# A change to a kernel

A Trainium2 kernel in raw Bass. Each change is traced through the code before it is run; then its result is given, and at the end why.

## The inputs

The reference program's inputs, by name, type and shape:

~~~text
x: float32 [3125, 128]
src: int32 [53125]
dst: int32 [53125]
edge_weight: float32 [53125]
L0_gnn_Wl: float32 [4, 128, 128]
L0_gnn_bl: float32 [4, 128]
L0_gnn_Wr: float32 [4, 128, 128]
L0_gnn_ln_w: float32 [4, 128]
L0_gnn_ln_b: float32 [4, 128]
L1_gnn_W: float32 [128, 128]
L1_gnn_b: float32 [128]
L2_gnn_Wq: float32 [128, 128]
L2_gnn_Wk: float32 [128, 128]
L2_gnn_Wv: float32 [128, 128]
L2_gnn_Wo: float32 [128, 128]
L2_gnn_bo: float32 [128]
L2_gnn_bn1_g: float32 [128]
L2_gnn_bn1_b: float32 [128]
L2_gnn_bn2_g: float32 [128]
L2_gnn_bn2_b: float32 [128]
L2_gnn_W1: float32 [128, 256]
L2_gnn_b1: float32 [256]
L2_gnn_W2: float32 [256, 128]
L2_gnn_b2: float32 [128]
L3_gnn_W: float32 [128, 128]
L3_gnn_b: float32 [128]
~~~

## The kernel

This version passes the check below. Parts that the changes do not touch are left out, as marked.

~~~python
import numpy as np
import concourse.bass as bass
from concourse import mybir
from contextlib import ExitStack, contextmanager
fp32, fp16, bf16, i32 = mybir.dt.float32, mybir.dt.float16, mybir.dt.bfloat16, mybir.dt.int32
ALU = mybir.AluOpType
ACT = mybir.ActivationFunctionType
AX = mybir.AxisListType
N, E, C = 3125, 53125, 128
HEADS, HD = 8, 16
TILE = 125
NT = N // TILE
LANES = 128
CH = -(-E // LANES)
CHP = CH + 24
E_PAD = CH * LANES
ROWS, ROWG = 104, CH // 104
NO_NODE = 4000.0
WN = 5
NW = N // WN
WKEYS = WN * NT
WCODES = WN * N
WBLK = NW // TILE
BATCH = 4
NBATCH = -(-NW // BATCH)
OHR = 3
MAGIC = 12582912.0
FAR = 16777216.0
GWN = 25
GW = N // GWN
GKEYS = GWN * NT
SA = 13
GHALF = SA * GWN
BK = 5
GSTEPS = -(-CH // BK)
BLK = 500
NBLK = N // BLK
EPS = 1e-5
GRP = 4
NG = CH // GRP
VW = C + HEADS
W_Q, W_S = 128, 88
def group_start(g):
    return min(max(30 * g - 43, 0), N - W_Q)
def chunk_start(c):
    return min(max(30 * (c // GRP) + 8 * (c % GRP) - 35, 0), N - W_S)
for c_ in range(CH):
    assert group_start(c_ // GRP) <= chunk_start(c_) and chunk_start(c_) + W_S <= group_start(c_ // GRP) + W_Q
def chunk_pieces(c):
    s, e = chunk_start(c), chunk_start(c) + W_S
    cuts = sorted({s, e} | {b * BLK for b in range(1, NBLK + 1) if s < b * BLK < e})
    return [(lo // BLK, lo, hi) for lo, hi in zip(cuts, cuts[1:])]
FIRST_OF = [min(c for c in range(CH) if any(p[0] == b for p in chunk_pieces(c))) // GRP for b in range(NBLK + 1)]
LAST_OF = [max(c for c in range(CH) if any(p[0] == b for p in chunk_pieces(c))) // GRP for b in range(NBLK + 1)]
assert all(FIRST_OF[b + 2] > LAST_OF[b] + 5 for b in range(NBLK - 1))
SPILL = 15
SPRAY = (slice(0, 112), slice(112, TILE))
ALPHA_LN = 4096.0
LN_BOUND = 11.4
class Steps:
    def __init__(self, eng, sem):
        self.eng, self.sem, self.n, self.base = eng, sem, 0, 0
    def done(self, ins):
        ins.then_inc(self.sem, 1)
        self.n += 1
    def wait(self):
        self.eng.wait_ge(self.sem, self.base + self.n)
    def run(self, ins):
        self.done(ins)
        self.wait()
    @contextmanager
    def loop(self, count, per):
        n0, base0 = self.n, self.base
        with self.eng.Fori(0, count) as i:
            self.base = base0 + i * per
            yield i
            assert self.n - n0 == per, (self.n - n0, per)
        self.base = base0
        self.n = n0 + per * count
def load_registers(nc, engine, row, hi, in_range=None):
    _, vals = nc.values_load_multi_w_load_instructions(row, engines=[engine], min_val=0, max_val=hi,
                                                       skip_runtime_bounds_check_because=in_range)
    return vals
def build(nc, x, src, dst, Wl, bl, Wr, ln_w, ln_b, W1g, b1g, Wq, Wk, Wv, Wo, bo, bn1_g, bn1_b,
          bn2_g, bn2_b, W1, b1, W2, b2, W3g, b3g, out):
    ET = mybir.EngineType
    V, S, G, T = nc.vector, nc.scalar, nc.gpsimd, nc.tensor
    dram = lambda name, shape, dt: nc.dram_tensor(name, shape, dt, kind="Internal").ap()
# ... lines 89 to 99 left out
    with ctx:
        def sb(name, shape, dt, scope=ctx):
            return scope.enter_context(nc.sbuf_tensor(name, shape, dt))
        def sem(name):
            return ctx.enter_context(nc.semaphore(name))
        ps = [ctx.enter_context(nc.psum_tensor(f"bank{i}", [128, 512], fp32)) for i in range(8)]
# ... lines 106 to 118 left out
        def carve_early(shape, dt):
            lanes, dims = shape[0], shape[1:]
            n = int(np.prod(dims)) * (2 if dt == fp32 else 1)
            view = early[0:lanes, early_at[0]:early_at[0] + n]
            early_at[0] += n + n % 2
            assert early_at[0] <= NT * 2 * C
            view = view.bitcast(fp32) if dt == fp32 else view
            names = "abc"[:len(dims)]
            if len(dims) == 1:
                return view
            return view.rearrange(f"p ({' '.join(names)}) -> p {' '.join(names)}", **{k: d for k, d in zip(names, dims)})
# ... lines 130 to 138 left out
        with s1:
# ... lines 140 to 179 left out
            WT = t("WT", [128, 10, C], fp32)
# ... lines 181 to 213 left out
            FULL = (E - N3) // LANES
            REST = E - N3 - FULL * LANES
            CONSTS = 6
            SETUP_CONSTS = 10
            def load_rows(eng, rows, arr, signal):
                eng.dma_start(rows[:, 0:ROWG - 1, :],
                              arr[0:N3].rearrange("(t r p) -> r t p", r=ROWS, p=LANES)).then_inc(signal, 16)
                eng.wait_ge(rows_cleared, 1)
                eng.dma_start(rows[0:FULL, ROWG - 1, :],
                              arr[N3:N3 + FULL * LANES].rearrange("(r p) -> r p", p=LANES)).then_inc(signal, 16)
                eng.dma_start(rows[FULL:FULL + 1, ROWG - 1, 0:REST], arr[E - REST:E].unsqueeze(0)).then_inc(signal, 16)
            with nc.Block() as block:
# ... lines 226 to 351 left out
                    def select(j):
                        dve.wait_ge(got_in[j], 16)
                        st.run(V.tensor_scalar(got[:, j, :], got[:, j, :], start_code[:, j:j + 1], 2.0 * WCODES, ALU.subtract, ALU.min))
                        st.run(V.tensor_scalar(far[:, j, :], got[:, j, 0:LANES], 0.0, FAR, ALU.is_lt, ALU.mult))
                        st.run(V.tensor_tensor(far[:, j, :], far[:, j, :], got[:, j, 0:LANES], ALU.add))
                        V.scalar_tensor_tensor(sel[:, j, :], got[:, j, LANES:2 * LANES], -float(TILE), far[:, j, :],
                                               ALU.max, ALU.min).then_inc(sel_ready, 1)
                    def decode(cols, bank, hits):
                        st.run(V.tensor_scalar(dec[:, cols], bank, -float(TILE // 2), 1.0 / TILE, ALU.add, ALU.mult))
                        st.run(V.tensor_scalar(kint[:, cols], dec[:, cols], MAGIC, None, ALU.add))
                        st.run(V.tensor_scalar(kcol[:, cols], kint[:, cols], -MAGIC, None, ALU.add))
                        st.done(V.scalar_tensor_tensor(slcol[:, cols], kcol[:, cols], -float(TILE), bank, ALU.mult, ALU.add))
                        st.run(V.tensor_scalar(dec[:, cols], kcol[:, cols], 0.0, None, ALU.is_ge))
                        st.run(V.scalar_tensor_tensor(kint[:, cols], kcol[:, cols], float(WKEYS), dec[:, cols], ALU.is_lt, ALU.mult))
                        st.done(V.tensor_reduce(out=hits, in_=kint[:, cols], axis=AX.X, op=ALU.add))
# ... lines 367 to 401 left out
                def _(pe):
                    pe.wait_ge(setup_step, SETUP_CONSTS)
                    T.matmul(ps[3][0:TILE, 0:8], zeros_h[0:1, 0:TILE], zeros_h[0:1, 0:8], start=True, stop=False, skip_group_check=True)
                    for g in range(ROWG):
                        pe.wait_ge(ended_ready, g + 1)
                        for j in range(WBLK):
                            last = T.matmul(ps[3][0:TILE, j:j + 1], ended[:, g, j * TILE:(j + 1) * TILE], ones_h[0:ROWS, 0:1],
                                            start=False, stop=(g == ROWG - 1), skip_group_check=True)
                    last.then_inc(chunk0_counted, 1)
                    pe.wait_ge(src_f, 1)
# ... lines 412 to 424 left out
                    pe.wait_ge(edge_ok_ready, 1)
                    T.matmul(ps[3][:, 8:10], ones[:, :], edge_ok[:, 4:6], start=True, stop=True, skip_group_check=True
                             ).then_inc(edge_ok_summed, 1)
        counts_all = sb("counts_all", [128, NT * N + 3], fp16)
        counts = counts_all[0:TILE, 0:NT * N].rearrange("p (s d) -> p s d", s=NT)
        s2 = ExitStack()
        with s2:
# ... lines 432 to 461 left out
            def not_all_hit(engine):
                return load_registers(nc, engine, flags[0:1, 0:4], 2)[0]
            def banks(slot):
                return ps[2 * slot][0:TILE, 0:GHALF], ps[2 * slot + 1][0:TILE, 0:GKEYS - GHALF]
            def in_batch(n):
                return min(BATCH, NW - n * BATCH)
            PER_BLK = BLK // (BATCH * WN)
            DEG_LAG = 3
            def degree_blocks_after(n):
                return [b for b in range(NBLK + 1) if min(b * PER_BLK + PER_BLK - 1 + DEG_LAG, NBATCH - 1) == n
                        or (b == NBLK and n == NBATCH - 1)]
            def degree_width(b):
                return min(BLK, N - b * BLK)
            with nc.Block() as block:
                @block.sync
                def _(sp):
                    sp.dma_start(keyN[:, :], dstf_d).then_inc(lanes_in, 16)
                    sp.dma_start(slN[:, :].bitcast(i32), srcidx_d).then_inc(lanes_in, 16)
                    sp.wait_ge(lanes_in, 32)
                @block.gpsimd
                def _(pool):
                    G.iota(iota_k[:, :].rearrange("p (s d) -> p s d", d=GWN), pattern=[[1, NT], [NT, GWN]], base=0,
                           channel_multiplier=0, allow_small_or_imprecise_dtypes=True).then_inc(gen_consts, 1)
                    G.iota(win_off[:, :], pattern=[[-GKEYS, GW]], base=0, channel_multiplier=0,
                           allow_small_or_imprecise_dtypes=True).then_inc(gen_consts, 1)
# ... lines 487 to 491 left out
                    def x_low():
                        V.scalar_tensor_tensor(parts[0][:, :, 1, :], xf[:, :, :], alpha[0:TILE, 0:1], parts[0][:, :, 0, :],
                                               ALU.mult, ALU.subtract).then_inc(x_low_ready, 1)
# ... lines 495 to 531 left out
                def _(pe):
                    pe.wait_ge(ones_ready, 1)
                    def degrees(b):
                        if b >= 2:
                            pe.wait_ge(deg_copied, b - 1)
                        w = degree_width(b)
                        for s in range(NT):
                            last = T.matmul(ps[4 + b % 2][:, 0:w], ones_h[:, :], counts[:, s, b * BLK:b * BLK + w],
                                            start=(s == 0), stop=(s == NT - 1))
                        last.then_inc(deg_done, 1)
                    def window(w, slot):
                        a, b = banks(slot)
                        pe.wait_ge(window_free, w + 1)
                        for o in (a, b):
                            T.matmul(o, zeros[:, :], iota_k[:, 0:o.shape[1]], start=True, stop=False, skip_group_check=True)
                        with pe.Fori(0, GSTEPS) as i:
                            n = w * GSTEPS + i
                            for k in range(BK):
                                pe.wait_ge(pair_ready, n * BK + k + 2)
                                T.matmul(a, gen_sl[:, k, 0:TILE], gen_key[:, k, 0:GHALF], start=False, stop=False,
                                         skip_group_check=True)
                                T.matmul(b, gen_sl[:, k, 0:TILE], gen_key[:, k, GHALF:GKEYS], start=False,
                                         stop=False, skip_group_check=True).then_inc(pair_free, 1)
                        for o in (a, b):
                            last = T.matmul(o[:, 0:2], zeros[:, :], iota_k[:, 0:2], start=False, stop=True, skip_group_check=True)
                        last.then_inc(window_done, 1)
                    general = not_all_hit(ET.PE)
# ... lines 559 to 583 left out
                    def take_degrees(b):
                        act.wait_ge(x_low_ready, 1)
                        act.wait_ge(deg_done, b + 1)
                        w = degree_width(b)
                        S.copy(inv_deg[:, b * BLK:b * BLK + w], ps[4 + b % 2][:, 0:w]).then_inc(deg_copied, 1)
                    def evacuate(w, slot):
                        a, b = banks(slot)
                        act.wait_ge(window_done, w + 1)
                        cols = bass.ds(w * GWN, GWN)
                        S.copy(counts[:, 0:SA, cols], a.rearrange("p (s d) -> p s d", d=GWN))
                        S.copy(counts[:, SA:NT, cols], b.rearrange("p (s d) -> p s d", d=GWN)).then_inc(window_free, 1)
# ... lines 595 to 612 left out
        PER = {
# ... lines 614 to 622 left out
        KINDS = ["sage", "sage", "sage", "sage_res", "message", "final"]
        PIN = [0, 1, 0, 1, 0, 1]
        W_AGG = [0, 1, 2, 3, 8, 9]
        W_SELF = [4, 5, 6, 7, None, 9]
        SEMS = {name: sem(name) for name in PER["sage"]}
        FROM_ONE = ("agg_scaled", "y_free", "y_done", "xt_copied", "out_done")
        def at(name, l, b, k=0):
            before = sum((NBLK + 1) * PER[KINDS[m]][name] for m in range(l)) + (name in FROM_ONE)
            return before + k + b * PER[KINDS[l]][name]
        def wait_before_last(eng, name, l, b):
            if not (isinstance(b, int) and l == b == 0):
                eng.wait_ge(SEMS[name], at(name, l, b) - 1)
# ... lines 635 to 641 left out
            def pair(j):
                early(j * 2 + 1, q, second)
                late(j * 2, q, first)
                early(j * 2 + 2, q, first)
                late(j * 2 + 1, q, second)
# ... lines 647 to 659 left out
        def over_blocks(eng, body):
            with eng.Fori(0, NBLK) as b:
                body(b, BLK // TILE)
            body(NBLK, (N - NBLK * BLK) // TILE)
        BIAS_STEPS = 9
# ... lines 665 to 680 left out
        def layers(ls):
            sl = ExitStack()
            with sl:
# ... lines 684 to 708 left out
                LOADS = {"sage": 5, "sage_res": 5, "message": 2, "final": 3}
                loaded = lambda l: 16 * sum(LOADS[KINDS[m]] for m in ls if m <= l)
                w_S = lambda name: SEMS[name]
                with nc.Block() as block:
                    @block.tensor
                    def _(pe):
# ... lines 715 to 736 left out
                        def project(l, b, nt, p):
                            own = W_SELF[l] is not None
                            wait_before_last(pe, "y_free", l, b)
                            pe.wait_ge(layer_in, loaded(l))
                            if own:
                                pe.wait_ge(bias_step, BIAS_STEPS * (ls.index(l) + 1))
                                T.matmul(y_ps[p][0:TILE, 0:nt * C], ones3[:, :],
                                         bias_rows[:, 0:nt, :].rearrange("p j c -> p (j c)"), start=True, stop=False, skip_group_check=True)
                                pe.wait_ge(w_S("xt_copied"), at("xt_copied", l, b, 1))
                            pe.wait_ge(w_S("agg_scaled"), at("agg_scaled", l, b, 1))
                            for j in range(nt):
                                y = y_ps[p][0:TILE, j * C:(j + 1) * C]
                                cols = slice(j * TILE, (j + 1) * TILE)
                                if own:
                                    T.matmul(y, xt_sb[:, cols], wt[:, 1, :], start=False, stop=False, skip_group_check=True)
                                last = T.matmul(y, agg_sb[:, cols], wt[:, 0, :], start=not own, stop=True, skip_group_check=own)
                            last.then_inc(w_S("y_done"), 1)
                        def turn_out(b, nt):
                            pe.wait_ge(w_S("parts_ready"), at("parts_ready", 4, b, 1))
                            pe.wait_ge(w_S("xt_copied"), at("xt_copied", 4, 0))
                            if b >= 2:
                                pe.wait_ge(x2_stats, b - 1)
                            for j in range(nt):
                                for part in range(2):
                                    last = T.matmul(xt_ps[b % 2][:, j * TILE:(j + 1) * TILE], parts[1][:, b * q + j, part, :],
                                                    ident_a[0:TILE, 4, :], start=(part == 0), stop=(part == 1))
                            last.then_inc(x2_turned, 1)
                        def project_and_turn(l, b, nt, p):
                            project(l, b, nt, p)
                            if KINDS[l] == "message":
                                if b:
                                    turn_out(b - 1, q)
                                if b == NBLK:
                                    turn_out(b, nt)
# ... lines 771 to 779 left out
                        def take_own(l, b, nt, p):
                            if W_SELF[l] is not None:
                                w = nt * TILE
                                act.wait_ge(w_S("xt_done"), at("xt_done", l, b, 1))
                                act.wait_ge(w_S("y_done"), at("y_done", l, b))
                                S.copy(xt_sb[:, 0:w], xt_ps[p][:, 0:w]).then_inc(w_S("xt_copied"), 1)
# ... lines 786 to 789 left out
                            def std_of(k):
                                act.wait_ge(w_S("stats_ready"), at("stats_ready", l, b, k))
                                S.activation(std[:, 0:nt], mv[:, 0:nt, 1], ACT.Sqrt, bias=eps_t[0:TILE, 0:1]).then_inc(w_S("std_ready"), 1)
# ... lines 793 to 839 left out
                            def statistics(of, k):
                                for j in range(nt):
                                    last = V.bn_stats(stats[:, j, :], of(j))
                                st.run(last)
                                dve.sem_inc(stats_taken, 1)
                                for j in range(nt):
                                    last = V.bn_aggr(mv[:, j, :], stats[:, j, :])
                                last.then_inc(w_S("stats_ready"), 1)
                                dve.wait_ge(w_S("std_ready"), at("std_ready", l, b, k))
                                st.run(V.reciprocal(rstd[:, 0:nt], std[:, 0:nt]))
                            def normalize(of):
                                for j in range(nt):
                                    last = V.tensor_scalar(z[:, j, :], of(j), mv[:, j, 0:1], rstd[:, j:j + 1], ALU.subtract, ALU.mult)
                                return last
# ... lines 854 to 891 left out
                        def x2_statistics(b, nt):
                            dve.wait_ge(x2_turned, b + 1)
                            V.bn_stats(bst[:, b, :], xt_ps[b % 2][:, 0:nt * TILE]).then_inc(x2_stats, 1)
                        def finish_and_count(l, b, nt, p):
                            finish(l, b, nt, p)
                            if KINDS[l] == "message":
                                if b:
                                    x2_statistics(b - 1, q)
                                if b == NBLK:
                                    x2_statistics(b, nt)
# ... lines 902 to 960 left out
                                def body(b, nt):
                                    sp.wait_ge(w_S("parts_ready"), at("parts_ready", l, b))
                                    sp.dma_start(x0[:, 0:nt, :], x[bass.ds(b * BLK, nt * TILE), :].rearrange("(t p) c -> p t c", p=TILE)
                                                 ).then_inc(w_S("x0_in"), 16)
                                over_blocks(sp, body)
                            if KINDS[l] == "final":
                                def body(b, nt):
                                    sp.wait_ge(w_S("z_ready"), at("z_ready", l, b, 1))
                                    sp.dma_start(out[bass.ds(b * BLK, nt * TILE), :].rearrange("(t p) c -> p t c", p=TILE),
                                                 z[:, 0:nt, :]).then_inc(w_S("out_done"), 16)
# ... lines 971 to 974 left out
        def carve(shape, dt=fp32):
            lanes, dims = shape[0], shape[1:]
            n = 2 * int(np.prod(dims))
            view = counts_all[0:lanes, arena_at[0]:arena_at[0] + n].bitcast(dt)
            arena_at[0] += n + (-n) % 16
            assert arena_at[0] <= NT * N + 3
            names = "abcde"[:len(dims)]
            if len(dims) == 1:
                return view
            return view.rearrange(f"p ({' '.join(names)}) -> p {' '.join(names)}", **{k: d for k, d in zip(names, dims)})
# ... lines 985 to 988 left out
        def transposed(pe, out_ps, tiles, nt):
            for j in range(nt):
                for part in range(2):
                    last = T.matmul(out_ps[:, j * TILE:(j + 1) * TILE], x2[:, tiles + j, part, :], ident_a[0:TILE, 4, :],
                                    start=(part == 0), stop=(part == 1))
            return last
        def blocks():
            for b in range(NBLK + 1):
                yield b, b * BLK, min(BLK, N - b * BLK), b * (BLK // TILE), min(BLK, N - b * BLK) // TILE
        def column(ap):
            return ap.unsqueeze(1)
# ... lines 1000 to 1004 left out
        with s5:
            t = lambda name, shape, dt: sb(name, shape, dt, s5)
            RING, SETS, WINS = 6, 3, 4
            Q = carve([TILE, NT, C])
# ... lines 1009 to 1011 left out
            VA = [carve([LANES, GRP, VW]) for _ in range(SETS)]
# ... lines 1013 to 1022 left out
            row_no = t("row_no", [LANES, 1], fp32)
            zrow = t("zrow", [1, 512], fp16)
            head_of = t("head_of", [HEADS, HEADS, HD], fp32)
            idx = [t("idx0", [LANES, 2], i32)]
# ... lines 1027 to 1049 left out
            score_ready = sem("score_ready")
# ... lines 1051 to 1073 left out
            with s4:
# ... lines 1075 to 1089 left out
                def q_store(sp, b, d0, w, t0, nt, signal):
                    to = q_d[d0:d0 + w, :].rearrange("(t p) c -> p t c", p=TILE)
                    for rows in SPRAY:
                        sp.dma_start(to[rows], Q[rows, t0:t0 + nt, :]).then_inc(signal, 16)
                with nc.Block() as block:
# ... lines 1095 to 1111 left out
                    def _(pool):
                        G.iota(iota_n[:, :], pattern=[[1, TILE]], base=0, channel_multiplier=0,
                               allow_small_or_imprecise_dtypes=True).then_inc(pool_consts, 1)
                        G.iota(win_start[:, :], pattern=[[-TILE, NT]], base=0, channel_multiplier=0,
                               allow_small_or_imprecise_dtypes=True).then_inc(pool_consts, 1)
                        G.iota(row_no[:, :], pattern=[[0, 1]], base=0, channel_multiplier=1,
                               allow_small_or_imprecise_dtypes=True).then_inc(pool_consts, 1)
                        G.memset(zrow[:, :], 0.0).then_inc(pool_consts, 1)
                    @block.tensor
                    def _(pe):
# ... lines 1122 to 1156 left out
                    def _(act):
# ... lines 1158 to 1160 left out
                        def norm(i):
                            act.wait_ge(x2_turned, min(i, NBLK) + NBLK if i >= 2 else NBLK + 1)
                            if i >= 2:
                                act.wait_ge(qkv_done, first_tile[i - 1])
                            w = order[i][2]
                            S.activation(hn_T[i % 2][:, 0:w], ps[2 + i % 2][:, 0:w], ACT.Identity,
                                         scale=bcol[:, 4:5], bias=bcol[:, 5:6]).then_inc(hn_ready, 1)
                        norm(0)
                        for i, (b, d0, w, t0, nt) in enumerate(order):
# ... lines 1170 to 1173 left out
                            for j in range(nt):
                                n = first_tile[i] + j
                                act.wait_ge(qkv_done, n + 1)
                                S.copy(kv_out[i % 2][:, j, :], kv_ps[n % 3][0:TILE, 0:2 * C]).then_inc(kv_copied, 1)
            pick_ps, wv_ps, den_ps = ps[0:2], ps[2:4], ps[4:6]
            a_ps = [ps[7][:, 32 * i:32 * i + 32].rearrange("p (k h) -> p k h", h=HEADS) for i in range(2)]
            iota_ps = ps[6][:, 0:W_S]
            sums_ps = [ps[6][:, 256 + 32 * i:288 + 32 * i] for i in range(2)]
            every = list(blocks())
            LATER = 5
            def windows_spanned(engine):
                return load_registers(nc, engine, flags[0:1, 0:4], NT)[1]
            def finished(g, lag):
                return [o for o in every if LAST_OF[o[0]] + lag == g]
            def h2_tiles(out_ps, b, t0, nt):
                for j in range(nt):
                    o = out_ps[:, j * TILE:(j + 1) * TILE]
                    T.matmul(o, wo[:, :], wvn[:, j * TILE:(j + 1) * TILE], start=True, stop=False)
                    for part in range(2):
                        last = T.matmul(o, x2[:, t0 + j, part, :], ident_a[0:TILE, 4, :], start=False, stop=(part == 1))
                return last
            with nc.Block() as block:
                @block.sync
                def _(sp):
                    def load_window(n):
                        if n >= WINS:
                            sp.wait_ge(qe_done, n - WINS + 1)
                            sp.wait_ge(win_in[n % WINS], 32 * (n // WINS))
                        s = group_start(n)
                        sp.dma_start(rel_rows[n % WINS][:, :],
                                     rel_rows_d[n * GRP * LANES:(n + 1) * GRP * LANES].unsqueeze(0).to_broadcast([LANES, GRP * LANES])
                                     ).then_inc(win_in[n % WINS], 16)
                        sp.dma_start(q_win[n % WINS][:, :], q_d[s:s + W_Q, :]).then_inc(win_in[n % WINS], 16)
# ... lines 1207 to 1225 left out
                    wide = windows_spanned(ET.Pool)
                    def gather(out_rows, table_d, index, signal):
                        G.indirect_dma_start(out=out_rows, out_offset=None, in_=table_d,
                                             in_offset=bass.IndirectOffsetOnAxis(ap=index, axis=0)).then_inc(signal, 16)
                    with pool.If(wide <= 1):
                        for g in range(NG):
                            if g >= RING:
                                pool.wait_ge(va_ready, g - RING + 1)
                            for k in range(GRP):
                                c = g * GRP + k
                                gather(kv[:, g % RING, k, :], kv_d, srcidx[:, c:c + 1], kv_in[g % RING])
                    with pool.Else():
                        G.memset(acc[:, :, :], 0.0).then_inc(gen_clear, 1)
                        pool.wait_ge(oh_ready, 1)
                        pool.sem_inc(pool_waits, 1)
                        pool.wait_ge(q_out_done, 32 * NBLK)
                        pool.sem_inc(pool_waits, 1)
                        with pool.Fori(0, CH) as c:
                            pool.wait_ge(gen_added, c * NT + 1)
                            pool.sem_inc(pool_waits, 1)
                            G.tensor_copy(idx[0][:, 0:1], srcidx[:, bass.ds(c, 1)]).then_inc(gen_idx, 1)
                            G.tensor_copy(idx[0][:, 1:2], qidx[:, bass.ds(c, 1)]).then_inc(gen_idx, 1)
                            pool.wait_ge(gen_idx, c * 2 + 2)
                            pool.sem_inc(pool_waits, 1)
                            gather(kv[:, 0, 0, :], kv_d, idx[0][:, 0:1], gen_in)
                            gather(kv[:, 0, 1, 0:C], q_d, idx[0][:, 1:2], gen_in)
                @block.vector
                def _(dve):
                    wide = windows_spanned(ET.DVE)
                    dve.wait_ge(pool_consts, 4)
                    V.tensor_copy(iota_ps, iota_n[:, 0:W_S]).then_inc(att_consts, 1)
                    dve.sem_inc(gen_added, 1)
                    dve.wait_ge(att_consts, 1)
                    def turned_hot(n):
                        dve.wait_ge(win_in[n % WINS], 32 * (n // WINS + 1))
                        if n >= SETS:
                            dve.wait_ge(qe_done, n - SETS + 1)
                        V.tensor_scalar(ohT[n % SETS][:, :, :].rearrange("p k e -> p (k e)"), rel_rows[n % WINS][:, :], row_no[:, 0:1],
                                        None, ALU.is_equal).then_inc(ohT_ready, 1)
                    def one_hot(n):
                        if n >= SETS:
                            dve.wait_ge(seg_done, n - SETS + 1)
                        shape = [LANES, GRP, W_S]
                        V.tensor_tensor(oh32[n % SETS][:, :, :], iota_ps.unsqueeze(1).to_broadcast(shape),
                                        reldst[:, n * GRP:(n + 1) * GRP].unsqueeze(2).to_broadcast(shape),
                                        ALU.is_equal).then_inc(oh_ready, 1)
                    def add_b2():
                        dve.wait_ge(cols_in, 16 * 7)
                        V.tensor_tensor(bcol6[:, 7:8], bcol6[:, 7:8], bcol6[:, 10:11], ALU.add).then_inc(b2_added, 1)
                    def invert(b, w):
                        dve.wait_ge(den_copied, b + 1)
                        V.tensor_scalar(den_sb[:, 0:w], den_sb[:, 0:w], 1e-30, None, ALU.max).then_inc(den_clear, 1)
                        dve.wait_ge(den_clear, b + 1)
                        V.reciprocal(den_sb[:, 0:w], den_sb[:, 0:w]).then_inc(rden_ready, 1)
                    def divide(b, w):
                        dve.wait_ge(wide_done, b + 1)
                        V.tensor_tensor(wvn[:, 0:w], wvn[:, 0:w], den_ps[b % 2][:, 0:w], ALU.mult).then_inc(wvn_ready, 1)
                    def statistics(b, d0, w):
                        dve.wait_ge(h2_copied, b + 1)
                        V.bn_stats(bst2[:, b, :], h2T[:, d0:d0 + w]).then_inc(h2_stats, 1)
                    with dve.If(wide <= 1):
                        for n in range(SETS):
                            turned_hot(n)
                        for g in range(NG + LATER + 1):
                            if g < NG:
                                r = g % RING
                                dve.wait_ge(kv_in[r], (g // RING + 1) * 16 * GRP)
                                dve.wait_ge(qe_done, g + 1)
                                if g:
                                    dve.wait_ge(score_sum, g)
                                V.tensor_tensor(prod[:, :, :], kv[:, r, :, 0:C],
                                                pick_ps[g % 2][:, 0:GRP * C].rearrange("p (k c) -> p k c", k=GRP),
                                                ALU.mult).then_inc(prod_ready, 1)
                                dve.wait_ge(prod_ready, g + 1)
                                V.tensor_reduce(out=sums_ps[g % 2], in_=prod[:, :, :].rearrange("p k (h c) -> p (k h) c", h=HEADS),
                                                axis=AX.X, op=ALU.add).then_inc(score_sum, 1)
                                dve.wait_ge(score_sum, g + 1)
                                V.tensor_scalar(score[g % 2][:, :], sums_ps[g % 2], 5.0, -5.0, ALU.min, ALU.max).then_inc(score_ready, 1)
                                one_hot(g)
                                if g + SETS < NG:
                                    turned_hot(g + SETS)
                                dve.wait_ge(a_ready, g + 1)
                                V.tensor_tensor(VA[g % SETS][:, :, 0:C].rearrange("p k (h c) -> p k h c", h=HEADS),
                                                kv[:, r, :, C:2 * C].rearrange("p k (h c) -> p k h c", h=HEADS),
                                                a_ps[g % 2].unsqueeze(3).to_broadcast([LANES, GRP, HEADS, HD]),
                                                ALU.mult).then_inc(va_ready, 1)
                            if g == 2:
                                add_b2()
                            for b, d0, w, t0, nt in finished(g, 2):
                                invert(b, w)
                            for b, d0, w, t0, nt in finished(g, 3):
                                divide(b, w)
                            for b, d0, w, t0, nt in finished(g, 5):
                                statistics(b, d0, w)
                    with dve.Else():
                        add_b2()
                        st = Steps(dve, acc_step)
                        dve.wait_ge(gen_dst_in, 16)
                        st.run(V.tensor_scalar(qidx_f, dst_l, float(N - 1), None, ALU.min))
                        st.run(V.tensor_copy(qidx, qidx_f))
                        dve.wait_ge(gen_clear, 1)
                        dve.sem_inc(oh_ready, 1)
                        with dve.Fori(0, CH) as c:
                            dve.wait_ge(gen_in, (c + 1) * 32)
                            V.tensor_tensor(prod[:, 0, :], kv[:, 0, 0, 0:C], kv[:, 0, 1, 0:C], ALU.mult).then_inc(prod_ready, 1)
                            V.tensor_scalar(rel_all[:, :], win_start[:, :], dst_l[:, bass.ds(c, 1)], None, ALU.add)
                            dve.wait_ge(prod_ready, c + 1)
                            V.tensor_reduce(out=score[0][:, 0:HEADS], in_=prod[:, 0, :].rearrange("p (h c) -> p h c", h=HEADS),
                                            axis=AX.X, op=ALU.add).then_inc(score_sum, 1)
                            dve.wait_ge(score_sum, c + 1)
                            V.tensor_scalar(score[0][:, 0:HEADS], score[0][:, 0:HEADS], 5.0, -5.0, ALU.min, ALU.max).then_inc(score_ready, 1)
                            dve.wait_ge(a_ready, c + 1)
                            V.tensor_tensor(VA[0][:, 0, 0:C].rearrange("p (h c) -> p h c", h=HEADS),
                                            kv[:, 0, 0, C:2 * C].rearrange("p (h c) -> p h c", h=HEADS),
                                            VA[0][:, 0, C:VW].unsqueeze(2).to_broadcast([LANES, HEADS, HD]), ALU.mult)
                            with dve.Fori(0, NT) as w:
                                dve.wait_ge(gen_added, c * NT + w + 1)
                                V.tensor_scalar(gen_hot, iota_n[:, 0:TILE], rel_all[:, bass.ds(w, 1)], None,
                                                ALU.is_equal).then_inc(gen_oh, 1)
                                dve.wait_ge(seg_done, c * NT + w + 1)
                                V.tensor_tensor(acc[:, bass.ds(w, 1), :], acc[:, bass.ds(w, 1), :],
                                                ps[4][0:TILE, 0:VW].unsqueeze(1), ALU.add).then_inc(gen_added, 1)
                        dve.wait_ge(gen_added, CH * NT + 1)
                        st.run(V.tensor_scalar(rden[:, :, :], acc[:, 0:NT, C:VW], 1e-30, None, ALU.max))
                        st.run(V.reciprocal(rden[:, :, :], rden[:, :, :]))
                        for b, d0, w, t0, nt in every:
                            wv = acc[:, t0:t0 + nt, 0:C].rearrange("p t (h c) -> p t h c", h=HEADS)
                            V.tensor_tensor(wv, wv, rden[:, t0:t0 + nt, :].unsqueeze(3).to_broadcast([TILE, nt, HEADS, HD]),
                                            ALU.mult).then_inc(wvn_ready, 1)
                        for b, d0, w, t0, nt in every:
                            statistics(b, d0, w)
                    dve.wait_ge(h2_stats, NBLK + 1)
                @block.tensor
                def _(pe):
                    pe.wait_ge(att_consts, 1)
                    wide = windows_spanned(ET.PE)
                    def pick(n):
                        pe.wait_ge(ohT_ready, n + 1)
                        if n >= 2:
                            pe.wait_ge(prod_ready, n - 1)
                        for k in range(GRP):
                            last = T.matmul(pick_ps[n % 2][:, k * C:(k + 1) * C], ohT[n % SETS][:, k, :], q_win[n % WINS][:, :],
                                            start=True, stop=True)
                        last.then_inc(qe_done, 1)
                    def open_block(b):
                        if b >= 2:
                            pe.wait_ge(h2_copied, b - 1)
                        w = every[b][2]
                        T.matmul(wv_ps[b % 2][:, 0:w], zrow[0:1, 0:C], zrow[0:1, 0:w], start=True, stop=False, skip_group_check=True)
                        T.matmul(den_ps[b % 2][0:HEADS, 0:w], zrow[0:1, 0:HEADS], zrow[0:1, 0:w], start=True, stop=False,
                                 skip_group_check=True)
                    def close_block(b):
                        T.matmul(wv_ps[b % 2][:, 0:2], zrow[0:1, 0:C], zrow[0:1, 0:2], start=False, stop=True, skip_group_check=True)
                        T.matmul(den_ps[b % 2][0:HEADS, 0:2], zrow[0:1, 0:HEADS], zrow[0:1, 0:2], start=False, stop=True,
                                 skip_group_check=True).then_inc(blk_done, 1)
                    def sums(n):
                        pe.wait_ge(va_ready, n + 1)
                        for b in range(NBLK + 1):
                            if FIRST_OF[b] == n:
                                open_block(b)
                        for k in range(GRP):
                            s = chunk_start(n * GRP + k)
                            for lhs, banks_of, m in ((VA[n % SETS][:, k, 0:C], wv_ps, C), (VA[n % SETS][:, k, C:VW], den_ps, HEADS)):
                                for b, lo, hi in chunk_pieces(n * GRP + k):
                                    last = T.matmul(banks_of[b % 2][0:m, lo - b * BLK:hi - b * BLK], lhs,
                                                    oh32[n % SETS][:, k, lo - s:hi - s], start=False, stop=False, skip_group_check=True)
                        last.then_inc(seg_done, 1)
                        for b in range(NBLK + 1):
                            if LAST_OF[b] == n:
                                close_block(b)
                    def widen(b, w):
                        pe.wait_ge(rden_ready, b + 1)
                        T.matmul(den_ps[b % 2][:, 0:w], head_of[:, :, :].rearrange("p h c -> p (h c)"), den_sb[:, 0:w],
                                 start=True, stop=True, skip_group_check=True).then_inc(wide_done, 1)
                    def project(b, t0, nt):
                        pe.wait_ge(wvn_ready, b + 1)
                        pe.wait_ge(cols_in, 16 * 7)
                        h2_tiles(den_ps[b % 2], b, t0, nt).then_inc(h2_done, 1)
                    with pe.If(wide <= 1):
                        for n in range(2):
                            pick(n)
                        for g in range(NG + LATER):
                            if 1 <= g <= NG:
                                sums(g - 1)
                            for b, d0, w, t0, nt in finished(g, 3):
                                widen(b, w)
                            for b, d0, w, t0, nt in finished(g, 4):
                                project(b, t0, nt)
                            if g + 2 < NG:
                                pick(g + 2)
                    with pe.Else():
                        pe.sem_inc(qe_done, NG)
                        with pe.Fori(0, CH) as c:
                            with pe.Fori(0, NT) as w:
                                pe.wait_ge(gen_oh, c * NT + w + 1)
                                T.matmul(ps[4][0:TILE, 0:VW], gen_hot, VA[0][:, 0, :], start=True,
                                         stop=True).then_inc(seg_done, 1)
                        pe.wait_ge(cols_in, 16 * 7)
                        for b, d0, w, t0, nt in every:
                            pe.wait_ge(wvn_ready, b + 1)
                            if b >= 2:
                                pe.wait_ge(den_copied, b - 1)
                            for j in range(nt):
                                last = T.transpose(ps[b % 2][:, j * TILE:(j + 1) * TILE], acc[:, t0 + j, 0:C], ident[0:TILE, 0:TILE])
                            last.then_inc(blk_done, 1)
                            pe.wait_ge(den_copied, b + 1)
                            if b >= 2:
                                pe.wait_ge(h2_copied, b - 1)
                            h2_tiles(ps[2 + b % 2], b, t0, nt).then_inc(h2_done, 1)
                @block.scalar
                def _(act):
                    wide = windows_spanned(ET.Activation)
                    def take_den(b, w):
                        act.wait_ge(blk_done, b + 1)
                        if b:
                            act.wait_ge(h2_done, b)
                        S.copy(wvn[:, 0:w], wv_ps[b % 2][:, 0:w])
                        S.copy(den_sb[:, 0:w], den_ps[b % 2][0:HEADS, 0:w]).then_inc(den_copied, 1)
                    def take_h2(bank, b, d0, w):
                        act.wait_ge(b2_added, 1)
                        act.wait_ge(h2_done, b + 1)
                        S.activation(h2T[:, d0:d0 + w], bank[:, 0:w], ACT.Identity, bias=bcol6[:, 7:8]).then_inc(h2_copied, 1)
                    with act.If(wide <= 1):
                        for g in range(NG + LATER):
                            if g < NG:
                                act.wait_ge(score_ready, g + 1)
                                if g >= SETS:
                                    act.wait_ge(seg_done, g - SETS + 1)
                                by_head = score[g % 2][:, :].rearrange("p (k h) -> p k h", h=HEADS)
                                S.activation(a_ps[g % 2], by_head, ACT.Exp)
                                S.activation(VA[g % SETS][:, :, C:VW], by_head, ACT.Exp).then_inc(a_ready, 1)
                            for b, d0, w, t0, nt in finished(g, 1):
                                take_den(b, w)
                            for b, d0, w, t0, nt in finished(g, 4):
                                take_h2(den_ps[b % 2], b, d0, w)
                    with act.Else():
                        act.dma_start(dst_l, dstf_d[:, 0:CH]).then_inc(gen_dst_in, 16)
                        with act.Fori(0, CH) as c:
                            act.wait_ge(score_ready, c + 1)
                            S.activation(VA[0][:, 0, C:VW], score[0][:, 0:HEADS], ACT.Exp).then_inc(a_ready, 1)
                        for b, d0, w, t0, nt in every:
                            act.wait_ge(blk_done, b + 1)
                            if b:
                                act.wait_ge(h2_done, b)
                            S.copy(wvn[:, 0:w], ps[b % 2][:, 0:w]).then_inc(den_copied, 1)
                            take_h2(ps[2 + b % 2], b, d0, w)
        arena_at[0] = arena_mid
        s6 = ExitStack()
        with s6:
            t = lambda name, shape, dt: sb(name, shape, dt, s6)
            hn = shared[:, 0:BLK]
            hid = [t(f"hid{i}", [C, 2, BLK], fp32) for i in range(2)]
            arena_at[0] = (NT - 1) * N + 16 - (NT - 1) * N % 16
            u = [carve([TILE, BLK // TILE, C]) for _ in range(2)]
            bmv = t("bmv6", [C, 2], fp32)
            bcol = bcol6
            stats = t("stats6", [TILE, 4, 6], fp32)
            mv = t("mv6", [TILE, 4, 2], fp32)
            std = t("std6", [TILE, 4], fp32)
            rstd = t("rstd6", [TILE, 4], fp32)
            bn2_step = sem("bn2_step")
            bn2_var = sem("bn2_var")
            bn2_std = sem("bn2_std")
            bn2_ready = sem("bn2_ready")
            hn2_ready = sem("hn2_ready")
            hid_done = sem("hid_done")
            hid_copied = sem("hid_copied")
            ff_done = sem("ff_done")
            u_ready = sem("u_ready")
            u_stats = sem("u_stats")
            u_std = sem("u_std")
            u_normed = sem("u_normed")
            hi_ready = sem("hi_ready")
            u_step = sem("u_step")
            with nc.Block() as block:
                @block.sync
                def _(sp):
                    for rows in SPRAY:
                        sp.dma_start(counts_all[rows, SPILL * N:(NT - 1) * N],
                                     counts_d[rows, 0:(NT - 1 - SPILL) * N]).then_inc(counts_back, 16)
                @block.tensor
                def _(pe):
                    def hidden(b, w):
                        pe.wait_ge(hn2_ready, b + 1)
                        if b:
                            pe.wait_ge(hid_copied, b)
                        for j in range(2):
                            last = T.matmul(ps[4 + j][:, 0:w], w1[:, j * C:(j + 1) * C], hn[:, 0:w], start=True, stop=True)
                        last.then_inc(hid_done, 1)
                    every = list(blocks())
                    pe.wait_ge(ff_in, 32)
                    hidden(0, BLK)
                    for b, d0, w, t0, nt in every:
                        if b < NBLK:
                            hidden(b + 1, every[b + 1][2])
                        pe.wait_ge(hid_copied, b + 1)
                        if b >= 2:
                            pe.wait_ge(u_ready, b - 1)
                        for j in range(nt):
                            y = ps[6 + b % 2][0:TILE, j * C:(j + 1) * C]
                            cols = slice(j * TILE, (j + 1) * TILE)
                            T.matmul(y, hid[b % 2][:, 0, cols], w2[:, 0, :], start=True, stop=False)
                            T.matmul(y, hid[b % 2][:, 1, cols], w2[:, 1, :], start=False, stop=False)
                            last = T.matmul(y, h2T[:, d0 + j * TILE:d0 + (j + 1) * TILE], ident[:, :], start=False, stop=True)
                        last.then_inc(ff_done, 1)
                @block.scalar
                def _(act):
                    every = list(blocks())
                    act.wait_ge(bn2_var, 1)
                    S.activation(bcol[:, 2:3], bmv[:, 1:2], ACT.Sqrt, bias=eps_t[:, 0:1]).then_inc(bn2_std, 1)
                    act.wait_ge(bn2_ready, 1)
                    def norm(b, d0, w):
                        if b:
                            act.wait_ge(hid_done, b)
                        S.activation(hn[:, 0:w], h2T[:, d0:d0 + w], ACT.Identity, scale=bcol[:, 4:5],
                                     bias=bcol[:, 5:6]).then_inc(hn2_ready, 1)
                    def relu(b, w):
                        act.wait_ge(hid_done, b + 1)
                        if b >= 2:
                            act.wait_ge(ff_done, b - 1)
                        for j in range(2):
                            last = S.activation(hid[b % 2][:, j, 0:w], ps[4 + j][:, 0:w], ACT.Relu, bias=bcol[:, 8 + j:9 + j])
                        last.then_inc(hid_copied, 1)
                    norm(*every[0][:3])
                    relu(0, BLK)
                    norm(*every[1][:3])
                    def high_part(b, t0, nt):
                        act.wait_ge(u_normed, b + 1)
                        S.activation(x2[:, t0:t0 + nt, 0, :], u[b % 2][:, 0:nt, :], ACT.Copy, scale=ALPHA_LN).then_inc(hi_ready, 1)
                    for b, d0, w, t0, nt in every:
                        if b < NBLK:
# ... lines 1557 to 1575 left out
                    def low_part(b, t0, nt):
                        dve.wait_ge(hi_ready, b + 1)
                        u_st.run(V.scalar_tensor_tensor(x2[:, t0:t0 + nt, 1, :], u[b % 2][:, 0:nt, :], ALPHA_LN,
                                                       x2[:, t0:t0 + nt, 0, :], ALU.mult, ALU.subtract))
# ... lines 1580 to 1604 left out
_INS = ["x", "src", "dst", "L0_gnn_Wl", "L0_gnn_bl", "L0_gnn_Wr", "L0_gnn_ln_w", "L0_gnn_ln_b", "L1_gnn_W", "L1_gnn_b",
        "L2_gnn_Wq", "L2_gnn_Wk", "L2_gnn_Wv", "L2_gnn_Wo", "L2_gnn_bo", "L2_gnn_bn1_g", "L2_gnn_bn1_b",
        "L2_gnn_bn2_g", "L2_gnn_bn2_b", "L2_gnn_W1", "L2_gnn_b1", "L2_gnn_W2", "L2_gnn_b2", "L3_gnn_W", "L3_gnn_b"]
def kernel(**inputs):
    import concourse.bacc as bacc
    from concourse.bass_utils import run_bass_kernel_spmd
    nc = bacc.Bacc("TRN2", target_bir_lowering=False, num_devices=1)
    arrays, args = {}, []
    for name in _INS:
        a = np.ascontiguousarray(inputs[name])
        arrays[f"in_{name}"] = a
        args.append(nc.dram_tensor(f"in_{name}", a.shape, mybir.dt.from_np(a.dtype), kind="ExternalInput").ap())
    out = nc.dram_tensor("out", (N, C), fp32, kind="ExternalOutput").ap()
    build(nc, *args, out)
    return run_bass_kernel_spmd(nc, [arrays], core_ids=[0]).results[0]["out"]
~~~

## The check

Each version is built for the chip and then run in the instruction-level simulator with its race detector on. The run must end, and the outputs must be finite and agree with the reference within bounds. A version can fail by a data race, a semaphore race, a deadlock, NaN or inf, wrong values, a read of memory that it has not written, or a refusal by the build. The simulator fills memory that was never written with NaN and refuses most reads of bytes that still belong to an earlier tile.

## Change 1, to the kernel above

~~~diff
--- before.py
+++ after.py
@@ -1363,6 +1363,8 @@
                         pe.wait_ge(ohT_ready, n + 1)
                         if n >= 2:
                             pe.wait_ge(prod_ready, n - 1)
+                        for _ in range(9):
+                            T.matmul(pick_ps[n % 2][:, :], zrow[0:1, 0:C], zrow[0:1, :], start=True, stop=True)
                         for k in range(GRP):
                             last = T.matmul(pick_ps[n % 2][:, k * C:(k + 1) * C], ohT[n % SETS][:, k, :], q_win[n % WINS][:, :],
                                             start=True, stop=True)
~~~

### Trace

1. The single hunk is in `pick(n)` on the tensor engine. After the waits on `ohT_ready` and `prod_ready`, nine matmuls are added into `pick_ps[n % 2][:, :]` (banks `ps[0]`, `ps[1]`, shape [128, 512] fp32), with `zrow[0:1, 0:C]` as stationary operand and `zrow[0:1, :]` as moving operand, `start=True, stop=True`. No semaphore is incremented; no tag, shape or index changes elsewhere.

2. Operand legality. `zrow = t("zrow", [1, 512], fp16)`: the stationary slice is [1, 128], the moving operand [1, 512], both fp16, contraction 1. The output is 128 partitions by 512 fp32, which is 2048 bytes, exactly one bank. The Trainium skill's PSUM page allows one matmul output up to one 2 KiB bank, 512 columns. `open_block` already uses `zrow[0:1, 0:C]` with `zrow[0:1, 0:w]`, w up to 500; 512 is within the tile. The loop variable `_` shadows nothing used in `pick`; `k` and `last` are set afterwards. Legal.

3. Who writes `zrow` before the first read? `G.memset(zrow[:, :], 0.0).then_inc(pool_consts, 1)` covers all 512 columns, in the earlier block on gpsimd. In this block DVE does `dve.wait_ge(pool_consts, 4)`. The printed Pool instructions that increment it are `iota_n`, `win_start`, `row_no`, `zrow`: four, so 4 needs all of them. Then `V.tensor_copy(iota_ps, ...).then_inc(att_consts, 1)`, and PE begins with `pe.wait_ge(att_consts, 1)`. Is the memset ordered before `pick(0)`? Yes: memset, `pool_consts` 4, DVE copy, `att_consts` 1, PE. `ohT_ready`, issued by DVE after that wait, gives a second chain. The zeros are finite, so no NaN enters.

4. Earlier users of banks 0 and 1 when n = 0 and 1: those picks have no `prod_ready` wait. The original four matmuls cover `k * C:(k + 1) * C` for k = 0..3, columns 0 to 511, the same whole bank on all 128 partitions. The fills touch no byte the old writes did not. Earlier readers of these banks belong to the preceding block; the old first write sat at the same point after the same waits, so the access set against them is identical.

5. Middle trip, n = 7: bank `ps[1]`, last filled by pick(5), read by DVE's product at g = 5: `V.tensor_tensor(prod..., pick_ps[g % 2][:, 0:GRP * C]...).then_inc(prod_ready, 1)`. `pe.wait_ge(prod_ready, n - 1)` is 6, the sixth product, g = 5. The fills come after this wait, so the read is done. Could DVE read the bank while the fills run? Its g = 7 product waits `qe_done, g + 1` = 8, put on the last real matmul of pick(7). Matmuls complete in program order by the TensorE page, so the fills have landed by then.

6. Last trip, NG = 416 // 4 = 104, since CH = ceil(53125 / 128) = 416. pick(103) is called at g = 101; it waits `prod_ready` 102, product g = 101, same parity bank 1. The added work waits on nothing new, so no cycle arises; `qe_done` still counts one per pick.

7. Do the fills spoil values or the has_written bits? Each real matmul has `start=True`, which clears the bank's bits and overwrites its own 128 columns. The four real matmuls cover the bank without accumulation, so zeros are replaced everywhere. Does a clear reach another open group? A zero region is one bank; `wv_ps` is banks 2 and 3, `den_ps` 4 and 5. Open groups there are untouched.

8. Is an accumulation group left open by the fills or repeated writes refused? Each has `stop=True`, so it closes itself; the real ones then start anew. Write after write on one bank from PE is in order, since the page says PSUM writes land in issue order. Different row tiles are the exception there: the fill uses one contraction row at start partition 0, the real matmul 128 rows also from partition 0. The fill and the following real matmuls thus could be of different row extent in one bank. Is that a collision? `open_block` followed by `sums` makes the same pairing, 1-row then 128-row into `wv_ps`, and the row position begins at 0 in both, so they overlap rows rather than run as distinct row tiles.

9. The Else branch does not call `pick`. The left-out part of `scale`-like lines does not bear on banks 0 and 1 here.

10. Forecast: a pass. The riskiest new access is the whole-bank zero write against DVE's previous product read, closed by `pe.wait_ge(prod_ready, n - 1)`; the values are closed by the four `start=True` overwrites. The fills read as array-warming work that leaves the result unchanged.

Verdict before the run: it passes the check (chance of passing: 95 in 100).

### Result

The version passed the check. It also gave the right result on a Trainium2 chip.

## Why change 1 passed

A near version failed with a data race:

~~~text
PsumBankConflict: PSUM bank conflict (core 0): Activation WRITE(bank7) and the earlier PE WRITE(bank7) both use PSUM bank 7, partitions 0-31, and nothing orders them: the earlier instruction is PE instruction #3210 and engine Activation is only synchronized with PE instructions through #3192.
Prior Instruction I-12476 :  PE Matmult out=[dt.float32@bank7_set+64:[[512, 128], [1, 448]]] in=[dt.float16@zrow_set+64:[[512, 1], [1, 448]], dt.float16@zrow_set:[[512, 1], [1, 128]]] start_tensor_calc=True stop_tensor_calc=True tile_size=(32, 128) tile_position=(0, 0) 
[cut]
~~~

From that version to this one:

~~~diff
--- before.py
+++ after.py
@@ -1364,4 +1364,6 @@
                         if n >= 2:
                             pe.wait_ge(prod_ready, n - 1)
+                        for _ in range(9):
+                            T.matmul(pick_ps[n % 2][:, :], zrow[0:1, 0:C], zrow[0:1, :], start=True, stop=True)
                         for k in range(GRP):
                             last = T.matmul(pick_ps[n % 2][:, k * C:(k + 1) * C], ohT[n % SETS][:, k, :], q_win[n % WINS][:, :],
@@ -1394,7 +1396,4 @@
                             if LAST_OF[b] == n:
                                 close_block(b)
-                    def stay_busy():
-                        for _ in range(10):
-                            T.matmul(ps[7][:, 64:512], zrow[0:1, 0:C], zrow[0:1, 64:512], start=True, stop=True, skip_group_check=True)
                     def widen(b, w):
                         pe.wait_ge(rden_ready, b + 1)
@@ -1417,5 +1416,4 @@
                             if g + 2 < NG:
                                 pick(g + 2)
-                                stay_busy()
                     with pe.Else():
                         pe.sem_inc(qe_done, NG)
~~~

The added matmuls write all of `ps[0]` or `ps[1]`, banks that DVE reads for the product. This could break if a fill met that read. `pe.wait_ge(prod_ready, n - 1)` stands before the fills, so the product of group n - 2, the last reader of that bank, has finished. The next reader waits for `qe_done`, which sits on the last real matmul of the pick. The Trainium skill's TensorE page has matmuls complete in program order, so that increment also covers the nine fills. Four `start=True` matmuls then overwrite all 512 columns.

The near version issued its filler after the pick, into `ps[7][:, 64:512]`, with no increment of its own; the next one on the queue, `seg_done` of the following `sums`, is not one that the Exp waits for in time. `a_ps` occupies columns 0 to 63 of the same bank, so the Activation write is likely `S.activation(a_ps[g % 2], by_head, ACT.Exp)`; the message does not name it. Its chain through `score_ready` and DVE reaches PE only through #3192, while the filler is #3210. Disjoint columns do not help. The deciding rule, from the message and the skill's PSUM page, is that two engines must be ordered per bank and partition quadrant.

The trace in hindsight. The forecast was right. Step 5 decided it: for n = 7 the wait value is 6, the product of g = 5, and `qe_done` 8 follows the fills. Recounted, 416 chunks and 104 groups hold, as does pick(103) waiting for 102 at g = 101. 

Step 4 rests on the old first write at the same point, with the preceding block partly left out. Step 9's remark on left-out "`scale`-like lines" is unsupported, since no such lines are printed. Step 8 leans on `open_block` for the 1-row and 128-row pairing; the message prints `tile_size=(32, 128)` at `tile_position=(0, 0)` for a one-row matmul, which agrees with a shared first row group. The passes in the simulator and on the chip raised no fault from either. "array-warming work" in step 10 is a guess at purpose.

To carry over. When filler matmuls are added, check that their whole PSUM bank, in the partition quadrants that they write, is free of other engines' accesses: a wait or a draining barrier before them must cover the other engines' earlier accesses there, and an increment on the last filler, on a later matmul, or on or behind a drain after them, or such a barrier, must gate the next one. Disjoint columns of a shared bank give no protection.
